# A change to a kernel

A Trainium2 kernel in Tile. Each change is traced through the code before it is run; then its result is given, and at the end why.

## The inputs

From the reference program:

~~~python
kernel_name = 'mk_prb_d2_jaxref_r8_2f1d19'
~~~

The reference program's inputs, by name, type and shape:

~~~text
L0_attn_x: float32 [8, 512, 128]
L0_attn_Wq: float32 [128, 128]
L0_attn_bq: float32 [128]
L0_attn_Wk: float32 [2, 128, 128]
L0_attn_bk: float32 [2, 128]
L0_attn_Wv: float32 [2, 128, 128]
L0_attn_bv: float32 [2, 128]
L0_attn_Wo: float32 [128, 128]
L0_attn_bo: float32 [128]
L0_attn_ln_g: float32 [128]
L0_attn_ln_b: float32 [128]
L0_ffn_router_w: float32 [8, 128]
L0_ffn_router_b: float32 [8]
L0_ffn_expert_w: float32 [8, 128, 128]
L0_ffn_expert_b: float32 [8, 128]
L1_attn_wq: float32 [128, 128]
L1_attn_wk: float32 [128, 128]
L1_attn_wv: float32 [128, 128]
L1_attn_wgq: float32 [128, 64]
L1_attn_wgk: float32 [128, 64]
L1_attn_wgv: float32 [128, 64]
L1_attn_r_out_w: float32 [64, 128]
L1_attn_gate_local_w: float32 [16, 8]
L1_attn_gate_remote_w: float32 [16, 8]
L1_attn_w_out: float32 [128, 128]
L1_ffn_gate_w: float32 [8, 128]
L1_ffn_w1: float32 [8, 128, 512]
L1_ffn_b1: float32 [8, 512]
L1_ffn_w2: float32 [8, 512, 128]
L1_ffn_b2: float32 [8, 128]
~~~

## The kernel

This version passes the check below. Parts that the changes do not touch are left out, as marked.

~~~python
from contextlib import ExitStack
import numpy as np
import concourse.bass as bass
import concourse.tile as tile
from concourse import mybir
from concourse._compat import with_exitstack
F32 = mybir.dt.float32
I32 = mybir.dt.int32
AF = mybir.ActivationFunctionType
ALU = mybir.AluOpType
AX = mybir.AxisListType
PSUM = bass.MemoryType.PSUM
DRAM = bass.MemoryType.DRAM
P = 128
B, N, C = 8, 512, 128
H, D = 16, 8
NT = N // P
E = 8
FF = 512
NFC = FF // P
W = 32
NB = N // W
NLAT = 64
LH, LC = 8, 64
CHUNK = N // NLAT
GB = 4
GT = GB * NT
TILES = (2 * GB * N + E * (P - 1)) // P
NEG = -1.0e30
SCALE = 1.0 / float(np.sqrt(np.float32(D)))
EPS = 1e-5
def _columns(widths):
    at, out = 0, {}
    for name, w in widths:
        out[name] = (at, at + w)
        at += w
    return out, at
_WCOL, _WN = _columns(
# ... lines 39 to 44 left out
_CCOL, _CN = _columns(
# ... lines 46 to 51 left out
def _constants():
    c = np.zeros((P, _CN), np.float32)
    p = np.arange(P)
    def put(name, a):
        lo, hi = _CCOL[name]
        c[: a.shape[0], lo:hi] = a.reshape(a.shape[0], hi - lo)
    put("ident", np.eye(P))
    put("heads", p[:, None] // D == p[None, :] // D)
    put("head16", p[:, None] // D == np.arange(H)[None, :])
    put("head4", (p[:, None] // D) % 4 == np.arange(4)[None, :])
    put("head8", np.arange(LC)[:, None] // D == np.arange(LH)[None, :])
    pair = 2 * np.arange(4)[None, :, None] + (p // NLAT)[:, None, None]
    put("gv", np.arange(LC)[None, None, :] // D == pair)
    i, j = (p % W)[:, None, None], np.arange(2 * W)[None, None, :]
    seen = (j > i) & (j <= i + W) & ((np.arange(NB // 2)[None, :, None] > 0) | (j >= W))
    put("lmask", np.where(seen, 0.0, NEG))
    pos = (np.arange(NT)[None, :] * P + p[:, None])[:, :, None]
    put("rmask", np.where(np.arange(NLAT)[None, None, :] <= pos // CHUNK, 0.0, NEG))
    put("first", np.broadcast_to(E - np.arange(E), (P, NT, E)))
    put("before", p[:, None] < p[None, :])
    put("iota", np.broadcast_to(p, (P, P)))
    put("part4", p[:, None] // NFC)
    put("chunk4", p[:, None] % NFC == np.arange(NFC)[None, :])
    put("token", np.arange(GT)[None, :] * P + p[:, None])
    return c
@with_exitstack
def two_layers_kernel(
    ctx: ExitStack,
    tc: tile.TileContext,
    x: bass.AP,
    wpack: bass.AP,
    cpack: bass.AP,
    bkv: bass.AP,
    router_b: bass.AP,
    expert_w: bass.AP,
    experts_b: bass.AP,
    r_out_w: bass.AP,
    w1: bass.AP,
    w2: bass.AP,
    out: bass.AP,
):
    nc = tc.nc
    const = ctx.enter_context(tc.tile_pool(name="const", bufs=1))
    io = ctx.enter_context(tc.tile_pool(name="io", bufs=2))
    keep = ctx.enter_context(tc.tile_pool(name="keep", bufs=2))
    work = ctx.enter_context(tc.tile_pool(name="work", bufs=2))
    small = ctx.enter_context(tc.tile_pool(name="small", bufs=2))
    dram = ctx.enter_context(tc.tile_pool(name="dram", bufs=4, space=DRAM))
    ps = ctx.enter_context(tc.tile_pool(name="ps", bufs=6, space=PSUM))
    ps_pv = ctx.enter_context(tc.tile_pool(name="ps_pv", bufs=1, space=PSUM))
    def load_x(b):
        t = io.tile([P, NT, C], F32, tag="x", name=f"x_{b}")
        nc.sync.dma_start(t, x[b].rearrange("(t p) c -> p t c", p=P))
        return t
    x_first = load_x(0)
    wsb = const.tile([P, _WN], F32, name="wsb")
    nc.sync.dma_start(wsb, wpack)
    csb = const.tile([P, _CN], F32, name="csb")
    nc.scalar.dma_start(csb, cpack)
    bkv_bc = const.tile([P, 4 * C], F32, name="bkv_bc")
    nc.sync.dma_start(bkv_bc, bkv.partition_broadcast(P))
    rb_bc = const.tile([P, E], F32, name="rb_bc")
    nc.sync.dma_start(rb_bc, router_b.partition_broadcast(P))
    we_sb = const.tile([P, E, C], F32, name="we_sb")
    nc.scalar.dma_start(we_sb, expert_w)
    eb_sb = const.tile([E, 2, C], F32, name="eb_sb")
    nc.sync.dma_start(eb_sb, experts_b)
    ro_sb = const.tile([LC, C], F32, name="ro_sb")
    nc.sync.dma_start(ro_sb, r_out_w)
    def wt(name):
        lo, hi = _WCOL[name]
        return wsb[:, lo:hi]
    def ct(name):
        lo, hi = _CCOL[name]
        return csb[:, lo:hi]
# ... lines 127 to 131 left out
    m_half = const.tile([P, NT], F32, name="m_half")
    nc.gpsimd.memset(m_half, -0.5)
    one = const.tile([P, 1], F32, name="one")
    nc.gpsimd.memset(one, 1.0)
    zero_b = const.tile([P, 1], F32, name="zero_b")
    nc.gpsimd.memset(zero_b, 0.0)
    zero = zero_b[:]
    ones = const.tile([P, P], F32, name="ones")
    nc.gpsimd.memset(ones, 1.0)
    wq0 = const.tile([P, C], F32, name="wq0")
    nc.vector.tensor_add(wq0, wt("q0"), ident)
    wkv0 = const.tile([P, 4, C], F32, name="wkv0")
# ... lines 144 to 149 left out
    bq_half = const.tile([P, 1], F32, name="bq_half")
    nc.vector.tensor_scalar_mul(bq_half, wt("bq"), 0.5)
    smask = const.tile([P, P], F32, name="smask")
    nc.vector.tensor_scalar_mul(smask, ct("heads"), 1.0 / (N * N))
    wgl = const.tile([P, 2, P], F32, name="wgl")
    nc.vector.tensor_scalar_mul(wgl[:, 0], ct("heads"), wt("gl"))
    nc.vector.tensor_scalar_mul(wgl[:, 1], ct("heads"), wt("gr"))
    wo1 = const.tile([P, C], F32, name="wo1")
    nc.vector.tensor_scalar_mul(wo1, wt("o1"), 0.5)
    hm8 = const.tile([LC, LH], F32, name="hm8")
    nc.vector.tensor_scalar_mul(hm8, ct("head8")[:LC], 1.0 / CHUNK)
    gvm = const.tile([P, 4, LC], F32, name="gvm")
# ... lines 162 to 164 left out
    b1r = const.tile([E * NFC, P], F32, name="b1r")
    def mm(o, lhsT, rhs, start=True, stop=True):
        nc.tensor.matmul(o, lhsT, rhs, start=start, stop=stop)
    def bank(name, parts=P):
        return ps.tile([parts, 512], F32, tag="bank", name=name)
# ... lines 170 to 172 left out
    def layernorm(dst, src, name):
        st = small.tile([P, NT, 6], F32, tag="st", name=f"st{name}")
        mv = small.tile([P, NT, 2], F32, tag="mv", name=f"mv{name}")
        for t in range(NT):
            nc.vector.bn_stats(st[:, t, :], src[:, t, :])
        for t in range(NT):
            nc.vector.bn_aggr(mv[:, t, :], st[:, t, :])
        ve = small.tile([P, NT], F32, tag="ve", name=f"ve{name}")
        nc.vector.tensor_scalar_add(ve, mv[:, :, 1], EPS)
        rstd = small.tile([P, NT], F32, tag="rstd", name=f"rstd{name}")
        nc.gpsimd.tensor_tensor(rstd, ve, m_half, ALU.pow)
        for t in range(NT):
            nc.vector.tensor_scalar(
                dst[:, t, :], src[:, t, :], mv[:, t, 0:1], rstd[:, t : t + 1],
                ALU.subtract, ALU.mult,
            )
    def transposed(src, name):
        tp = bank(f"tp{name}")
        for t in range(NT):
            nc.tensor.transpose(tp[:, t * P : (t + 1) * P], src[:, t, :], ident)
        return tp
    def inverse_norm(ss, shape, name):
        y = small.tile(shape, F32, tag="nr", name=f"nr{name}", bufs=1)
        t = small.tile(shape, F32, tag="nt", name=f"nt{name}", bufs=1)
# ... lines 197 to 199 left out
        for _ in range(3):
# ... lines 201 to 205 left out
        rn = small.tile(shape, F32, tag="rn", name=f"rn{name}")
        nc.vector.reciprocal(rn, t)
        return rn
    def gates(xT, wr, bias, name, picks=(None,), g=None):
        lp = bank(f"lp{name}")
        for t in range(NT):
            mm(lp[:, t * E : (t + 1) * E], xT[:, t * P : (t + 1) * P], wr)
        lpv = lp[:, : NT * E].rearrange("p (t e) -> p t e", e=E)
        sh = [P, NT, E]
        lg = small.tile(sh, F32, tag="lg", name=f"lg{name}")
        if bias is None:
            nc.vector.tensor_copy(lg, lpv)
        else:
            nc.vector.tensor_tensor(lg, lpv, bias.unsqueeze(1).to_broadcast(sh), ALU.add)
        def spread(a):
            return a.unsqueeze(2).to_broadcast(sh)
        def top_of(v, k, one_hot=None):
            mx = small.tile([P, NT], F32, tag=f"mx{k}", name=f"mx{k}{name}")
            nc.vector.tensor_reduce(mx, v, AX.X, ALU.max)
            eq = small.tile(sh, F32, tag=f"eq{k}", name=f"eq{k}{name}")
            nc.vector.tensor_tensor(eq, v, spread(mx), ALU.is_equal)
            nc.vector.tensor_tensor(eq, eq, first_pri, ALU.mult)
            pm = small.tile([P, NT], F32, tag=f"pm{k}", name=f"pm{k}{name}")
            nc.vector.tensor_reduce(pm, eq, AX.X, ALU.max)
            if one_hot is None:
                one_hot = small.tile(sh, F32, tag=f"oh{k}", name=f"oh{k}{name}")
            nc.vector.tensor_tensor(one_hot, eq, spread(pm), ALU.is_equal)
            return mx, one_hot
        mx, chosen = top_of(lg, 0, picks[0])
        ex = small.tile(sh, F32, tag="ex", name=f"ex{name}")
        nc.vector.tensor_tensor(ex, lg, spread(mx), ALU.subtract)
        nc.scalar.activation(ex, ex, AF.Exp, bias=zero)
        se = small.tile([P, NT], F32, tag="se", name=f"se{name}")
        nc.vector.tensor_reduce(se, ex, AX.X, ALU.add)
        rs = small.tile([P, NT], F32, tag="rse", name=f"rse{name}")
        nc.vector.reciprocal(rs, se)
        if len(picks) == 2:
            l2 = small.tile(sh, F32, tag="l2", name=f"l2{name}")
            nc.vector.scalar_tensor_tensor(l2, chosen, NEG, lg, ALU.mult, ALU.add)
            _, second = top_of(l2, 1, picks[1])
            both = small.tile(sh, F32, tag="both", name=f"both{name}")
            nc.vector.tensor_add(both, chosen, second)
            chosen = both
        if g is None:
            g = small.tile(sh, F32, tag="g", name=f"g{name}")
        nc.vector.tensor_mul(g, ex, chosen)
        nc.vector.tensor_tensor(g, g, spread(rs), ALU.mult)
        return g
    def gate_rows(g, name):
        gp = bank(f"gp{name}")
        for t in range(NT):
            nc.tensor.transpose(gp[:E, t * P : (t + 1) * P], g[:, t, :], ident)
        gT = keep.tile([E, N], F32, tag="gT", name=f"gT{name}")
        nc.scalar.copy(gT, gp[:E])
        return gT
    def spread_gate(gd, e, name):
        g = keep.tile([P, N], F32, tag="gbc", name=f"gbc{name}_{e}", bufs=4)
        nc.sync.dma_start(g, gd[e].partition_broadcast(P))
        return g
    def softmax(sps, mask, n, name):
        k = 512 // n
        sh = [P, k, n]
        sm = work.tile(sh, F32, tag="sm", name=f"sm{name}")
        nc.vector.tensor_tensor(sm, sps.rearrange("p (k n) -> p k n", n=n), mask, ALU.add)
        mx = small.tile([P, k], F32, tag="amx", name=f"amx{name}")
        nc.vector.tensor_reduce(mx, sm, AX.X, ALU.max)
        pe = work.tile(sh, F32, tag="pe", name=f"pe{name}", bufs=3)
        nc.gpsimd.tensor_tensor(
            pe, sm, mx.unsqueeze(2).to_broadcast(sh), ALU.subtract
        )
        nc.scalar.activation(pe, pe, AF.Exp, bias=zero, scale=SCALE)
        sd = small.tile([P, k], F32, tag="asd", name=f"asd{name}")
        nc.vector.tensor_reduce(sd, pe, AX.X, ALU.add)
        rd = small.tile([P, k], F32, tag="ard", name=f"ard{name}")
        nc.vector.reciprocal(rd, sd)
        pr = work.tile(sh, F32, tag="pr", name=f"pr{name}")
        nc.gpsimd.tensor_tensor(pr, pe, rd.unsqueeze(2).to_broadcast(sh), ALU.mult)
        return pr.rearrange("p k n -> p (k n)").rearrange("p (t q) -> p t q", q=P)
    middle, late = {}, {}
    x_rows = [dram.tile([GB * N, C], F32, tag="xr", name=f"x_rows_{h}", bufs=2) for h in range(B // GB)]
    y_rows = [dram.tile([TILES * P, C], F32, tag="yr", name=f"y_rows_{h}", bufs=2) for h in range(B // GB)]
    picked = [
        keep.tile([P, 2, GT, E], F32, tag="picked", name=f"picked_{h}") for h in range(B // GB)
    ]
    weight = [keep.tile([P, GT, E], F32, tag="weight", name=f"weight_{h}") for h in range(B // GB)]
    places = {}
    def layer0(b):
        nm = f"_{b}"
        x_sb = xs.pop(b)
        xn = work.tile([P, NT, C], F32, tag="tok", name="xn" + nm, bufs=6)
        layernorm(xn, x_sb, "a" + nm)
        yield
        tp = transposed(xn, "a" + nm)
        xT = keep.tile([P, N], F32, tag="xT", name="xT" + nm, bufs=1)
        nc.scalar.copy(xT, tp)
        yield
        kv = work.tile([P, NT, 4 * C], F32, tag="kv", name="kv" + nm, bufs=1)
        for t in range(NT):
            kp = bank(f"kp{nm}_{t}")
            mm(kp, xT[:, t * P : (t + 1) * P], wkv0.rearrange("p k c -> p (k c)"))
            nc.vector.tensor_tensor(kv[:, t, :], kp, bkv_bc, ALU.add)
        kk = kv[:, :, : 2 * C]
        k2 = work.tile([P, NT, 2 * C], F32, tag="k2", name="k2" + nm, bufs=1)
        nc.scalar.activation(k2, kk, AF.Tanh, bias=zero, scale=0.5)
        nc.vector.scalar_tensor_tensor(k2, k2, 1.0, kk, ALU.add, ALU.mult)
        ks = work.tile([P, NT, 2 * C], F32, tag="ks", name="ks" + nm, bufs=1)
        nc.scalar.activation(ks, k2, AF.Square, bias=one[:])
# ... lines 313 to 315 left out
        q2 = work.tile([P, N], F32, tag="tok", name="q2" + nm, bufs=6)
        nc.scalar.activation(q2, qp, AF.Tanh, bias=bq_half[:], scale=0.5)
        qx = work.tile([P, N], F32, tag="tok", name="qx" + nm, bufs=6)
        nc.vector.tensor_scalar_add(qx, qp, wt("bq"))
        nc.vector.scalar_tensor_tensor(q2, q2, 1.0, qx, ALU.add, ALU.mult)
        nc.vector.tensor_scalar_add(q2, q2, 1.0)
        qs = work.tile([P, N], F32, tag="tok", name="qs" + nm, bufs=6)
        nc.scalar.activation(qs, q2, AF.Square, bias=zero)
        yield
        g = gates(xT, wt("r0"), rb_bc[:], "0" + nm)
        yield
        k8 = "p t (h d) -> p (t h) d"
        ss = small.tile([P, NT * 2 * H], F32, tag="ss", name="ss" + nm, bufs=1)
        nc.vector.tensor_reduce(ss, ks.rearrange(k8, d=D), AX.X, ALU.add)
        rk = inverse_norm(ss, [P, NT * 2 * H], "k" + nm)
        nc.vector.scalar_tensor_tensor(
            ks.rearrange(k8, d=D), k2.rearrange(k8, d=D), 1.0,
            rk.unsqueeze(2).to_broadcast([P, NT * 2 * H, D]), ALU.add, ALU.mult,
        )
        gT = gate_rows(g, "0" + nm)
        gd = dram.tile([E, N], F32, tag="gd", name="gd" + nm)
        nc.sync.dma_start(gd, gT)
        yield
        np_ = bank("np" + nm)
        for t in range(NT):
            mm(np_[:, t * H : (t + 1) * H], qs[:, t * P : (t + 1) * P], ct("head16"))
        nq = small.tile([P, NT * H], F32, tag="nq", name="nq" + nm)
# ... lines 343 to 353 left out
        s0 = work.tile([P, C], F32, tag="s0", name="s0" + nm, bufs=1)
        nc.vector.tensor_mul(s0, sp[:, :C], smask)
        s01 = work.tile([P, C], F32, tag="s01", name="s01" + nm, bufs=1)
# ... lines 357 to 359 left out
        for t in range(NT):
            ts = slice(t * P, (t + 1) * P)
            mm(op[:, ts], q2[:, ts], s01)
        o = work.tile([P, NT, C], F32, tag="tok", name="o" + nm, bufs=6)
        nc.vector.tensor_tensor(
# ... lines 365 to 368 left out
        on = work.tile([P, NT, C], F32, tag="tok", name="on" + nm, bufs=6)
        layernorm(on, o, "b" + nm)
        yield
        rp = bank("rp" + nm)
        mm(rp, eb_sb[:, 0, :], gT, stop=False)
        for e in range(E):
            xg = work.tile([P, N], F32, tag="xg", name=f"xg{nm}_{e}")
            eng = nc.gpsimd if e % 2 else nc.vector
            eng.tensor_tensor(xg, xT, spread_gate(gd, e, "0" + nm), ALU.mult)
            mm(rp, we_sb[:, e, :], xg, start=False, stop=False)
            if e == 1:
                tp = transposed(on, "b" + nm)
                oT = work.tile([P, N], F32, tag="tok", name="oT" + nm, bufs=6)
                nc.vector.tensor_scalar(oT, tp, wt("ln_g"), wt("ln_b"), ALU.mult, ALU.add)
            yield
        mm(rp, wt("o0"), oT, start=False)
        rT = work.tile([P, NT, P], F32, tag="tok", name="rT" + nm, bufs=6)
        nc.scalar.activation(
            rT.rearrange("p t n -> p (t n)"), rp, AF.Identity, bias=wt("bo")
        )
        yield
        tp = transposed(rT, "c" + nm)
        x1 = keep.tile([P, NT, C], F32, tag="x1", name="x1" + nm, bufs=B)
        nc.vector.tensor_add(
# ... lines 393 to 395 left out
        xn2 = work.tile([P, NT, C], F32, tag="tok", name="xn2" + nm, bufs=6)
        layernorm(xn2, x1, "d" + nm)
        h, hb = divmod(b, GB)
        nc.sync.dma_start(
            x_rows[h][hb * N : (hb + 1) * N].rearrange("(t p) c -> p t c", p=P), xn2
        )
        yield
        tp = transposed(xn2, "d" + nm)
        x2p = keep.tile([P, W + N], F32, tag="x2p", name="x2p" + nm, bufs=4)
        nc.vector.memset(x2p[:, :W], 0.0)
        nc.scalar.copy(x2p[:, W:], tp)
        x2 = x2p[:, W:]
        yield
        ts = slice(hb * NT, (hb + 1) * NT)
        gates(
            x2, wt("r1"), None, "1" + nm, (picked[h][:, 0, ts], picked[h][:, 1, ts]),
            weight[h][:, ts],
        )
        middle[b] = (x1, x2p)
        yield
    def attention1(b):
        nm = f"_{b}"
# ... lines 418 to 422 left out
        qT = work.tile([P, N], F32, tag="qT", name="qT" + nm, bufs=1)
        nc.scalar.copy(qT, pj)
        qe = work.tile([P, NB, 4, W], F32, tag="qe", name="qe" + nm, bufs=1)
# ... lines 426 to 431 left out
        kT = work.tile([P, W + N], F32, tag="kT", name="kT" + nm, bufs=1)
# ... lines 433 to 437 left out
        pool = work.tile([P, 2, NLAT], F32, tag="pool", name="pool" + nm)
# ... lines 439 to 444 left out
        lq = work.tile([LC, N], F32, tag="lq", name="lq" + nm, bufs=1)
        nc.scalar.copy(lq, pj)
        lke = work.tile([LC, LH, NLAT], F32, tag="lke", name="lke" + nm, bufs=1)
# ... lines 448 to 453 left out
        vw = work.tile([P, 2, 4, C], F32, tag="vw", name="vw" + nm, bufs=1)
        for hf in range(2):
            pj = bank(f"vj{nm}_{hf}")
            for pr in range(4):
                for par in range(2):
# ... lines 459 to 462 left out
                    )
            nc.scalar.copy(vw[:, hf], pj.rearrange("p (a c) -> p a c", c=C))
        yield
        pj = bank("lv" + nm)
        mm(pj[:, :LC], pool[64:].rearrange("p a n -> p (a n)"), ident[64:, 64:])
        lve = work.tile([P, 4, LC], F32, tag="lve", name="lve" + nm, bufs=1)
# ... lines 469 to 471 left out
        gsb = work.tile([P, 2, N], F32, tag="gsb", name="gsb" + nm, bufs=1)
# ... lines 473 to 477 left out
        rem_p = ps_pv.tile([LC, N], F32, tag="pv", name="rem_p" + nm)
        aT = keep.tile([P, N], F32, tag="aT", name="aT" + nm, bufs=2)
        loc = work.tile([P, N], F32, tag="tok", name="loc" + nm, bufs=6)
        pvs = {}
        def scores(u):
            sps = bank(f"sc{nm}_{u}")
            if u < NT:
                mm(sps, lq[:, u * P : (u + 1) * P], lke.rearrange("p h n -> p (h n)"))
                return softmax(
                    sps, rmask[:, u : u + 1, :].to_broadcast([P, LH, NLAT]), NLAT, f"{nm}_{u}"
                )
            hf, r = divmod(u - NT, 4)
            rows = slice(32 * r, 32 * r + 32)
            for j in range(8):
                blk = 8 * hf + j
                mm(
                    sps[:, j * 64 : (j + 1) * 64],
                    qe[rows, blk].rearrange("p h q -> p (h q)"),
                    kT[rows, blk * W : (blk + 2) * W],
                )
            mask = lmask[:, 1:2, :].to_broadcast([P, 8, 2 * W]) if hf else lmask
            return softmax(sps, mask, 2 * W, f"{nm}_{u}")
        def turned(u, pr):
            tp = transposed(pr, f"u{nm}_{u}")
            pT = work.tile([P, 4, P], F32, tag="pT", name=f"pT{nm}_{u}", bufs=3)
            cp = nc.vector.tensor_copy if u % 2 else nc.scalar.copy
            cp(pT.rearrange("p a q -> p (a q)"), tp)
            return pT
        def values(u, pT):
            if u < NT:
                for hp in range(4):
                    mm(
                        rem_p[:, u * P : (u + 1) * P], lve[:, hp, :], pT[:, hp, :],
                        start=hp == 0, stop=hp == 3,
                    )
                if u == NT - 1:
                    rem = work.tile([LC, N], F32, tag="rem", name="rem" + nm, bufs=1)
                    nc.scalar.copy(rem, rem_p)
                    pj = bank("ro" + nm)
                    mm(pj, ro_sb, rem)
                    nc.vector.scalar_tensor_tensor(
                        aT, gsb[:, 1, :], 1.0, pj, ALU.add, ALU.mult
                    )
                return
            hf, r = divmod(u - NT, 4)
            rows = slice(32 * r, 32 * r + 32)
            if r == 0:
                pvs[hf] = ps_pv.tile([P, 2, 4, 4, W], F32, tag="pv", name=f"pv{nm}_{hf}")
            pv = pvs[hf]
            for a in range(4):
                for par in range(2):
                    half = slice(64 * par, 64 * par + 64)
                    mm(
                        pv[rows, par, a].rearrange("p h q -> p (h q)"),
                        vw[half, hf, a, rows], pT[half, a, :],
                    )
            if r < 3:
                return
            lv = loc[:, hf * 256 : (hf + 1) * 256].rearrange(
                "p (a r q) -> p a r q", r=2, q=W
            )
            for par in range(2):
                own = lv[:, :, par, :]
                nc.vector.tensor_scalar_mul(own, pv[:, par, :, 0, :], head4[:, 0:1])
                for hl in range(1, 4):
                    nc.vector.scalar_tensor_tensor(
                        own, pv[:, par, :, hl, :], head4[:, hl : hl + 1], own,
                        ALU.mult, ALU.add,
                    )
# ... lines 547 to 569 left out
    def route(h):
        nm = f"_{h}"
        pick, n2 = picked[h], 2 * GT
        m = small.tile([P, GT, E], F32, tag="m", name="m" + nm, bufs=1)
# ... lines 574 to 581 left out
        run = small.tile([P, 2, half + GT, E], F32, tag="run", name="run" + nm, bufs=1)
        nc.vector.memset(run[:, :, :half], 0.0)
        nc.vector.tensor_copy(run[:, 0, half:], tot[:, : GT * E].rearrange("p (t e) -> p t e", e=E))
        at, step = 0, 1
# ... lines 586 to 591 left out
        ni = small.tile([P, E], I32, tag="ni", name="ni" + nm, bufs=1)
        nc.vector.tensor_scalar_add(ni, run[:, at, half + GT - 1], float(P - 1))
        nc.vector.tensor_single_scalar(ni, ni, 7, ALU.arith_shift_right)
        upto = small.tile([P, 2, 4 + E], F32, tag="upto", name="upto" + nm, bufs=1)
# ... lines 596 to 603 left out
        base = small.tile([P, E], F32, tag="base", name="base" + nm, bufs=1)
        nc.vector.tensor_scalar_mul(base, upto[:, ut, 3 : 3 + E], float(P))
        yield
        past = small.tile([P, TILES, E], F32, tag="past", name="past" + nm, bufs=1)
# ... lines 608 to 612 left out
        own = small.tile([P, TILES], F32, tag="own", name="own" + nm, bufs=1)
        nc.vector.tensor_reduce(own, past, AX.X, ALU.add)
        nc.vector.tensor_scalar_min(own, own, float(E - 1))
        own_i = small.tile([1, TILES], I32, tag="own_i", name="own_i" + nm)
        nc.vector.tensor_copy(own_i, own[:1])
        ek = E * NFC
        oh = small.tile([ek, TILES], F32, tag="oh", name="oh" + nm, bufs=1)
        nc.vector.tensor_scalar(oh, own[:ek], ct("part4")[:ek], None, ALU.is_equal)
        ohk = small.tile([ek, NFC, TILES], F32, tag="ohk", name="ohk" + nm, bufs=1)
# ... lines 622 to 627 left out
        bias = small.tile([P, NFC, TILES], F32, tag="bias", name="bias" + nm)
        nc.scalar.copy(bias, bp[:, : NFC * TILES].rearrange("p (k j) -> p k j", j=TILES))
        yield
        pos = small.tile([P, GT, E], F32, tag="pos", name="pos" + nm, bufs=1)
# ... lines 632 to 639 left out
        both = small.tile(sh, F32, tag="pw", name="pw" + nm, bufs=1)
        nc.vector.tensor_tensor(both, pick, pos.unsqueeze(1).to_broadcast(sh), ALU.mult)
        place = small.tile([P, n2], F32, tag="place", name="place" + nm, bufs=1)
        nc.vector.tensor_reduce(place, both.rearrange("p a t e -> p (a t) e"), AX.X, ALU.add)
        place_i = small.tile([P, n2], I32, tag="place_i", name="place_i" + nm)
        nc.vector.tensor_copy(place_i, place)
        gw = small.tile([P, n2], F32, tag="gw", name="gw" + nm, bufs=1)
        both = small.tile(sh, F32, tag="pw", name="gpw" + nm, bufs=1)
        nc.vector.tensor_tensor(both, pick, weight[h].unsqueeze(1).to_broadcast(sh), ALU.mult)
        nc.vector.tensor_reduce(gw, both.rearrange("p a t e -> p (a t) e"), AX.X, ALU.add)
        ji = small.tile([P, n2], I32, tag="ji", name="ji" + nm, bufs=1)
        nc.vector.tensor_single_scalar(ji, place_i, 7, ALU.arith_shift_right)
        jf = small.tile([P, n2], F32, tag="jf", name="jf" + nm, bufs=1)
        nc.vector.tensor_copy(jf, ji)
        rf = small.tile([P, n2], F32, tag="rf", name="rf" + nm, bufs=1)
        nc.vector.scalar_tensor_tensor(rf, jf, -float(P), place, ALU.mult, ALU.add)
        yield
        inv = bank("inv" + nm)
        for q in range(n2 // NT):
            ts = slice(q * NT, (q + 1) * NT)
            ohr = work.tile([P, NT, P], F32, tag="tok", name=f"ohr{nm}_{q}", bufs=6)
            nc.vector.tensor_tensor(
                ohr, ct("iota").unsqueeze(1).to_broadcast([P, NT, P]),
                rf[:, ts].unsqueeze(2).to_broadcast([P, NT, P]), ALU.is_equal,
            )
            shj = [P, NT, TILES]
            ohj = small.tile(shj, F32, tag="ohj", name=f"ohj{nm}_{q}", bufs=1)
# ... lines 667 to 670 left out
            tw = small.tile([P, 2, NT, TILES], F32, tag="tw", name=f"tw{nm}_{q}", bufs=1)
            t0 = (q * NT) % GT
            nc.gpsimd.tensor_tensor(
                tw[:, 0], ohj, ct("token")[:, t0 : t0 + NT].unsqueeze(2).to_broadcast(shj), ALU.mult
            )
            nc.gpsimd.tensor_tensor(
                tw[:, 1], ohj, gw[:, ts].unsqueeze(2).to_broadcast(shj), ALU.mult
            )
            for t in range(NT):
                mm(
                    inv[:, : 2 * TILES].rearrange("p (a j) -> p a j", j=TILES),
                    ohr[:, t], tw[:, :, t],
                    start=q == 0 and t == 0, stop=q == n2 // NT - 1 and t == NT - 1,
                )
            yield
        token_i = small.tile([P, TILES], I32, tag="token_i", name="token_i" + nm)
        nc.vector.tensor_copy(token_i, inv[:, :TILES])
        scale = small.tile([P, TILES], F32, tag="scale", name="scale" + nm)
        nc.vector.tensor_copy(scale, inv[:, TILES : 2 * TILES])
        places[h] = (place_i, token_i, scale, bias, own_i)
        yield
    QUAD, AHEAD = 4, 2
    def experts1(h):
        nm = f"_{h}"
        place_i, token_i, scale, bias, own_i = places[h]
        ws, xgs, xts, hts = {}, {}, {}, {}
        def fetch(j):
            if j % QUAD == 0:
                n = min(QUAD, TILES - j)
                _, regs = nc.values_load_multi_w_load_instructions(
                    own_i[0:1, j : j + n], engines=(mybir.EngineType.SP,), min_val=0, max_val=E - 1,
                    skip_runtime_bounds_check_because="a count of experts, held under E on the chip",
                )
                fetch.regs = regs
            w = work.tile([P, 2 * FF], F32, tag="w12", name=f"w12{nm}_{j}", bufs=AHEAD + 1)
            e = bass.ds(fetch.regs[j % QUAD], 1)
            nc.sync.dma_start(w[:, :FF], w1[e].rearrange("e p f -> (e p) f"))
            nc.sync.dma_start(
                w[:, FF:].rearrange("p (k c) -> p k c", c=C),
                w2[e].rearrange("e (k p) c -> p (e k) c", p=P),
            )
            ws[j] = w
        def gather(q):
            js = range(q * QUAD, min((q + 1) * QUAD, TILES))
            if not len(js):
                return
            xg = work.tile([P, QUAD, C], F32, tag="xgt", name=f"xgt{nm}_{q}", bufs=2)
            for a, j in enumerate(js):
                nc.gpsimd.indirect_dma_start(
                    xg[:, a], None, x_rows[h],
                    bass.IndirectOffsetOnAxis(ap=token_i[:, j : j + 1], axis=0),
                )
            xgs[q] = xg
        def turn(q):
            if q not in xgs:
                return
            xg = xgs.pop(q)
            n = min(QUAD, TILES - q * QUAD)
            tp = bank(f"tpx{nm}_{q}")
            for a in range(n):
                nc.tensor.transpose(tp[:, a * P : (a + 1) * P], xg[:, a], ident)
            xt = work.tile([P, QUAD * P], F32, tag="xt", name=f"xt{nm}_{q}", bufs=2)
            nc.scalar.copy(xt[:, : n * P], tp[:, : n * P])
            xts[q] = xt
# ... lines 735 to 741 left out
        for j in range(TILES + 1):
            if j < TILES:
# ... lines 744 to 755 left out
                ht = work.tile([P, NFC, P], F32, tag="ht", name=f"ht{nm}_{j}", bufs=2)
# ... lines 757 to 762 left out
            if j:
# ... lines 764 to 771 left out
                if a == 0:
                    ys = work.tile([P, QUAD, C], F32, tag="ys", name=f"ys{nm}_{q}", bufs=2)
# ... lines 774 to 781 left out
    def output(b):
        nm = f"_{b}"
# ... lines 784 to 786 left out
        yg = work.tile([P, 2, NT, C], F32, tag="yg", name="yg" + nm, bufs=1)
        for a in range(2):
            for t in range(NT):
                col = a * GT + hb * NT + t
                nc.gpsimd.indirect_dma_start(
                    yg[:, a, t], None, y_rows[h],
                    bass.IndirectOffsetOnAxis(ap=place_i[:, col : col + 1], axis=0),
                )
        yield
        nc.gpsimd.tensor_tensor(yg[:, 0], yg[:, 0], yg[:, 1], ALU.add)
        nc.gpsimd.tensor_tensor(x1, x1, yg[:, 0], ALU.add)
        nc.sync.dma_start(out[b].rearrange("(t p) c -> p t c", p=P), x1)
        yield
    def load_next(b):
        xs[b] = load_x(b)
        yield
    xs = {0: x_first}
    plan = []
    def put(stage, arg, steps, begin, end):
        plan.append((stage, arg, steps, begin, end))
    L0, A1 = 56.0, 78.0
    for b in range(B):
        if b:
            put(load_next, b, 1, (b - 1) * L0, (b - 1) * L0 + 1)
        put(layer0, b, 21, b * L0, (b + 1) * L0 + 12)
        put(attention1, b, 21, L0 + 14 + b * A1, L0 + 14 + (b + 1) * A1 + 6)
    F0, F1 = GB * L0 + 14, B * L0 + 14
    put(route, 0, 14, F0, F0 + 20)
    put(experts1, 0, 2 * TILES + 2, F0 + 20, F1)
    put(route, 1, 14, F1, F1 + 20)
    put(experts1, 1, 2 * TILES + 2, F1 + 20, L0 + 14 + B * A1 - 10)
    for b in range(B):
        done = max(L0 + 14 + (b + 1) * A1 + 6, F1 if b < GB else L0 + 14 + B * A1 - 10) + 2
        put(output, b, 3, done, done + 20)
    events = sorted(
        (begin + (k + 0.5) / steps * (end - begin), n, k)
        for n, (_, _, steps, begin, end) in enumerate(plan)
        for k in range(steps)
    )
    running = {n: stage(arg) for n, (stage, arg, _, _, _) in enumerate(plan)}
    for _, n, k in events:
        last = k == plan[n][2] - 1
        if n in running and next(running[n], "done") == "done":
            del running[n]
        elif last:
            for _ in running.pop(n):
                pass
_OUTS = [((B, N, C), "float32")]
def _laid_out(i):
    np_ = {k: np.asarray(v) for k, v in i.items()}
    parts = {
        "q0": np_["L0_attn_Wq"].T,
        "kv0": np.concatenate([w.T for n in ("Wk", "Wv") for w in np_["L0_attn_" + n]], 1),
        "o0": np_["L0_attn_Wo"].T,
        "r0": np_["L0_ffn_router_w"].T,
        "q1": np_["L1_attn_wq"],
        "k1": np_["L1_attn_wk"],
        "v1": np_["L1_attn_wv"],
        "gq": np_["L1_attn_wgq"],
        "gkv": np.concatenate([np_["L1_attn_wgk"], np_["L1_attn_wgv"]], 1),
        "o1": np_["L1_attn_w_out"],
        "r1": np_["L1_ffn_gate_w"].T,
        "bq": np_["L0_attn_bq"].reshape(P, 1),
        "bo": np_["L0_attn_bo"].reshape(P, 1),
        "ln_g": np_["L0_attn_ln_g"].reshape(P, 1),
        "ln_b": np_["L0_attn_ln_b"].reshape(P, 1),
        "gl": np_["L1_attn_gate_local_w"].reshape(P, 1),
        "gr": np_["L1_attn_gate_remote_w"].reshape(P, 1),
        "b1": np_["L1_ffn_b1"].reshape(E * NFC, P).T,
    }
    return {
        "x": np_["L0_attn_x"],
        "wpack": np.concatenate([parts[n] for n in _WCOL], 1),
        "cpack": _constants(),
        "bkv": np.concatenate([np_["L0_attn_bk"].reshape(-1), np_["L0_attn_bv"].reshape(-1)]),
        "router_b": np_["L0_ffn_router_b"],
        "expert_w": np_["L0_ffn_expert_w"].transpose(2, 0, 1),
        "experts_b": np.stack([np_["L0_ffn_expert_b"], np_["L1_ffn_b2"]], 1),
        "r_out_w": np_["L1_attn_r_out_w"],
        "w1": np_["L1_ffn_w1"],
        "w2": np_["L1_ffn_w2"],
    }
def kernel(**inputs):
# ... lines 870 to 873 left out
    arrays, args = {}, []
    for name, a in _laid_out(inputs).items():
        a = np.ascontiguousarray(a)
        arrays[f"in_{name}_dram"] = a
        args.append(nc.dram_tensor(f"in_{name}_dram", a.shape, mybir.dt.from_np(a.dtype), kind="ExternalInput").ap())
    for i, (shape, dtype) in enumerate(_OUTS):
        dt = mybir.dt.from_np(np.dtype(dtype))
        args.append(nc.dram_tensor(f"out_{i}_dram", shape, dt, kind="ExternalOutput").ap())
# ... lines 882 to 886 left out
~~~

## The check

Each version is built for the chip and then run in the instruction-level simulator with its race detector on. The run must end, and the outputs must be finite and agree with the reference within bounds. A version can fail by a data race, a semaphore race, a deadlock, NaN or inf, wrong values, a read of memory that it has not written, or a refusal by the build. The simulator fills memory that was never written with NaN and refuses most reads of bytes that still belong to an earlier tile. Tile gives a tile its slot at its first write; tiles of one tag take their slots in the order in which the code first writes them, while other ready work may be reordered; a deadlock over slots is found when the kernel is built.

## Change 1, to the kernel above

~~~diff
--- before.py
+++ after.py
@@ -74,6 +74,211 @@
     put("chunk4", p[:, None] % NFC == np.arange(NFC)[None, :])
     put("token", np.arange(GT)[None, :] * P + p[:, None])
     return c
+class Op:
+    __slots__ = (
+        "engine", "emit", "uses", "time", "delay", "rank", "after", "before", "start", "end",
+        "missing", "opens", "claims", "index", "follows",
+    )
+class Recorder:
+    AHEAD = 60.0
+    ENGINES = {"tensor": "PE", "vector": "DVE", "scalar": "ACT", "gpsimd": "POOL", "sync": "SP"}
+    def __init__(self, nc):
+        self.nc = nc
+        self.ops, self.seen, self.tiles = [], {}, {}
+        self.stage = (0.0, 0.0)
+        self.marks = []
+        for name in self.ENGINES:
+            setattr(self, name, _Engine(self, name))
+    def begin(self, start, end):
+        self.marks.append((len(self.ops), start, end))
+    def add(self, engine, emit, writes, reads, time, delay):
+        op = Op()
+        op.engine, op.emit, op.time, op.delay = engine, emit, time, delay
+        op.index, op.follows = len(self.ops), None
+        op.uses = [(a, True) for a in writes] + [(a, False) for a in reads]
+        self.ops.append(op)
+    @staticmethod
+    def _box(ap):
+        t = ap.tensor
+        pairs = [tuple(p) for p in ap.ap]
+        if getattr(ap, "space", None) == DRAM or str(ap.space).endswith(bass.MemoryType.DRAM):
+            lo = ap.offset
+            return t, 0, 1, lo, lo + sum((n - 1) * s for s, n in pairs) + 1
+        pitch = int(np.prod(list(t.shape)[1:]))
+        p0, lo = divmod(ap.offset, pitch)
+        return t, p0, p0 + pairs[0][1], lo, lo + sum((n - 1) * abs(s) for s, n in pairs[1:]) + 1
+    def _links(self):
+        bounds = [m[0] for m in self.marks] + [len(self.ops)]
+        for (at, start, end), stop in zip(self.marks, bounds[1:]):
+            total = sum(op.time for op in self.ops[at:stop]) or 1.0
+            done = 0.0
+            for op in self.ops[at:stop]:
+                op.rank = start + (end - start) * done / total
+                done += op.time
+        log = {}
+        for op in self.ops:
+            op.after, op.before, op.opens = {}, [], []
+            if op.follows:
+                op.after[op.follows.index] = op.follows
+            for ap, write in op.uses:
+                t, p0, p1, lo, hi = self._box(ap)
+                past = log.setdefault(t.name, [])
+                if not past and getattr(t, "tag", None) is not None:
+                    op.opens.append(t)
+                kept = []
+                for entry in past:
+                    other, w, q0, q1, l, h = entry
+                    if (write or w) and other is not op and p0 < q1 and q0 < p1 and lo < h and l < hi:
+                        op.after[other.index] = other
+                        if write and p0 <= q0 and q1 <= p1 and lo <= l and h <= hi:
+                            continue
+                    kept.append(entry)
+                kept.append((op, write, p0, p1, lo, hi))
+                log[t.name] = kept
+                if getattr(t, "tag", None) is not None:
+                    users = self.tiles.setdefault(t.name, [t, []])[1]
+                    if not users or users[-1] is not op:
+                        users.append(op)
+                    earlier = users[:1]
+                    if t._space == PSUM and op.engine == "PE":
+                        earlier += [u for u in users[-2:-1] if u.engine == "PE"]
+                    for other in earlier:
+                        if other is not op:
+                            op.after[other.index] = other
+        for op in self.ops:
+            for other in op.after.values():
+                other.before.append(op)
+    def order(self):
+        self._links()
+        slots, holders = {}, {}
+        for t, users in self.tiles.values():
+            slots.setdefault(t.tag, [0.0] * (t.tag_meta.bufs or 1))
+        left = {name: len(users) for name, (t, users) in self.tiles.items()}
+        uses = {}
+        for name, (t, users) in self.tiles.items():
+            for op in users:
+                uses.setdefault(op.index, []).append(t)
+        promised = {}
+        for op in self.ops:
+            op.claims = list(op.opens)
+            for t in op.opens:
+                if t._space == PSUM:
+                    for user in self.tiles[t.name][1]:
+                        op.claims += [c for c in user.opens if c not in op.claims]
+        queues = {}
+        for op in sorted(self.ops, key=lambda op: (op.rank, op.index)):
+            for t in op.opens:
+                if t._space != PSUM:
+                    queues.setdefault(t.tag, []).append(t.name)
+        at_head = {tag: 0 for tag in queues}
+        by_rank = sorted(self.ops, key=lambda op: (op.rank, op.index))
+        oldest = 0
+        free = dict.fromkeys(("PE", "DVE", "ACT", "POOL", "SP"), 0.0)
+        ready = {e: [] for e in free}
+        for op in self.ops:
+            op.missing = len(op.after)
+            op.start, op.end = 0.0, None
+            if not op.missing:
+                ready[op.engine].append(op)
+        out = []
+        while len(out) < len(self.ops):
+            best = None
+            while by_rank[oldest].end is not None:
+                oldest += 1
+            limit = by_rank[oldest].rank + self.AHEAD
+            for e, ops in ready.items():
+                pick = None
+                for op in ops:
+                    if op.rank > limit:
+                        continue
+                    at = op.start
+                    for t in op.claims:
+                        if t.name in promised:
+                            if t in op.opens:
+                                at = max(at, promised[t.name])
+                        elif slots[t.tag] and (
+                            t.tag not in queues or queues[t.tag][at_head[t.tag]] == t.name
+                        ):
+                            at = max(at, min(slots[t.tag]))
+                        else:
+                            at = None
+                            break
+                    if at is None:
+                        continue
+                    key = (max(at, free[e]), op.rank, op.index)
+                    if pick is None or key < pick[0]:
+                        pick = (key, op)
+                if pick is not None and (best is None or pick[0] < best[0]):
+                    best = pick
+            if best is None:
+                raise RuntimeError("no instruction can begin: too few buffers")
+            (at, _, _), op = best
+            e = op.engine
+            ready[e].remove(op)
+            for t in op.claims:
+                if t.name not in promised:
+                    promised[t.name] = min(slots[t.tag])
+                    slots[t.tag].remove(promised[t.name])
+                    if t.tag in queues:
+                        at_head[t.tag] += 1
+            op.start, op.end = at, at + op.time
+            free[e] = op.end
+            for t in uses.get(op.index, ()):
+                left[t.name] -= 1
+                holders[t.name] = max(holders.get(t.name, 0.0), op.end + op.delay)
+                if not left[t.name]:
+                    slots[t.tag].append(holders[t.name])
+            for other in op.before:
+                lag = 0.0 if other.engine == e and op.delay < 1.0 else op.delay
+                other.start = max(other.start, op.end + lag)
+                other.missing -= 1
+                if not other.missing:
+                    ready[other.engine].append(other)
+            out.append(op)
+        return out
+    def emit(self, tc):
+        order = self.order()
+        self.span = max(op.end for op in order)
+        with tc.manual_schedule():
+            for op in order:
+                op.emit()
+class _Engine:
+    def __init__(self, recorder, name):
+        self._r, self._name = recorder, name
+    def __getattr__(self, method):
+        r, name = self._r, self._name
+        call = getattr(getattr(r.nc, name), method)
+        def record(*args, **kwargs):
+            aps = [a for a in (*args, *kwargs.values()) if isinstance(a, bass.AP)]
+            aps += [
+                a.ap for a in (*args, *kwargs.values()) if isinstance(a, bass.IndirectOffsetOnAxis)
+            ]
+            time, delay = _duration(name, method, aps)
+            r.add(r.ENGINES[name], lambda: call(*args, **kwargs), aps[:1], aps[1:], time, delay)
+        return record
+def _duration(engine, method, aps):
+    def free(ap):
+        return int(np.prod(list(ap.shape)[1:]))
+    out = free(aps[0])
+    if "dma" in method:
+        size = 4e-6 * int(np.prod(list(aps[0].shape)))
+        return (1.0, 2.4) if engine == "gpsimd" else (0.07, 2.2 + 5.0 * size)
+    if engine == "tensor":
+        if method == "transpose":
+            return 0.11, 0.2
+        return 2 * max(0.00084 * free(aps[2]), 0.05 + 0.00047 * free(aps[1])), 0.2
+    n = max([out] + [free(a) for a in aps[1:2]])
+    if engine == "scalar":
+        return (0.18 if method == "copy" else 0.27) + 0.00083 * n, 0.08
+    if engine == "gpsimd":
+        if n < 8:
+            return 1.05, 0.08
+        return 0.05 + 0.0022 * n, 0.08
+    if method == "reciprocal":
+        return 0.15 + 0.0062 * n, 0.06
+    sbuf = all(bass.MemoryType.PSUM not in str(a.space) for a in aps)
+    fast = sbuf and method in ("tensor_scalar", "tensor_scalar_mul", "tensor_scalar_add", "tensor_copy", "memset")
+    return 0.155 + (0.00055 if fast else 0.00104) * n, 0.06
 @with_exitstack
 def two_layers_kernel(
     ctx: ExitStack,
@@ -90,7 +295,8 @@
     w2: bass.AP,
     out: bass.AP,
 ):
-    nc = tc.nc
+    nc = Recorder(tc.nc)
+    nc.begin(0.0, 0.0)
     const = ctx.enter_context(tc.tile_pool(name="const", bufs=1))
     io = ctx.enter_context(tc.tile_pool(name="io", bufs=2))
     keep = ctx.enter_context(tc.tile_pool(name="keep", bufs=2))
@@ -259,7 +465,7 @@
         nc.scalar.copy(gT, gp[:E])
         return gT
     def spread_gate(gd, e, name):
-        g = keep.tile([P, N], F32, tag="gbc", name=f"gbc{name}_{e}", bufs=4)
+        g = keep.tile([P, N], F32, tag="gbc", name=f"gbc{name}_{e}", bufs=3)
         nc.sync.dma_start(g, gd[e].partition_broadcast(P))
         return g
     def softmax(sps, mask, n, name):
@@ -292,7 +498,7 @@
     def layer0(b):
         nm = f"_{b}"
         x_sb = xs.pop(b)
-        xn = work.tile([P, NT, C], F32, tag="tok", name="xn" + nm, bufs=6)
+        xn = work.tile([P, NT, C], F32, tag="xn", name="xn" + nm, bufs=1)
         layernorm(xn, x_sb, "a" + nm)
         yield
         tp = transposed(xn, "a" + nm)
@@ -313,13 +519,13 @@
         yield
         qp = bank("qp" + nm)
         mm(qp, wq0, xT)
-        q2 = work.tile([P, N], F32, tag="tok", name="q2" + nm, bufs=6)
+        q2 = work.tile([P, N], F32, tag="q2", name="q2" + nm, bufs=1)
         nc.scalar.activation(q2, qp, AF.Tanh, bias=bq_half[:], scale=0.5)
-        qx = work.tile([P, N], F32, tag="tok", name="qx" + nm, bufs=6)
+        qx = work.tile([P, N], F32, tag="qx", name="qx" + nm, bufs=1)
         nc.vector.tensor_scalar_add(qx, qp, wt("bq"))
         nc.vector.scalar_tensor_tensor(q2, q2, 1.0, qx, ALU.add, ALU.mult)
         nc.vector.tensor_scalar_add(q2, q2, 1.0)
-        qs = work.tile([P, N], F32, tag="tok", name="qs" + nm, bufs=6)
+        qs = work.tile([P, N], F32, tag="qs", name="qs" + nm, bufs=1)
         nc.scalar.activation(qs, q2, AF.Square, bias=zero)
         yield
         g = gates(xT, wt("r0"), rb_bc[:], "0" + nm)
@@ -360,29 +566,29 @@
         for t in range(NT):
             ts = slice(t * P, (t + 1) * P)
             mm(op[:, ts], q2[:, ts], s01)
-        o = work.tile([P, NT, C], F32, tag="tok", name="o" + nm, bufs=6)
+        o = work.tile([P, NT, C], F32, tag="xn", name="o" + nm, bufs=1)
         nc.vector.tensor_tensor(
             o.rearrange("p t (h d) -> p (t h) d", d=D),
             op.rearrange("p (h d) -> p h d", d=D),
             rq.unsqueeze(2).to_broadcast([P, NT * H, D]), ALU.mult,
         )
-        on = work.tile([P, NT, C], F32, tag="tok", name="on" + nm, bufs=6)
+        on = work.tile([P, NT, C], F32, tag="qx", name="on" + nm, bufs=1)
         layernorm(on, o, "b" + nm)
         yield
         rp = bank("rp" + nm)
         mm(rp, eb_sb[:, 0, :], gT, stop=False)
         for e in range(E):
-            xg = work.tile([P, N], F32, tag="xg", name=f"xg{nm}_{e}")
+            xg = work.tile([P, N], F32, tag=f"xg{e % 2}", name=f"xg{nm}_{e}", bufs=1)
             eng = nc.gpsimd if e % 2 else nc.vector
             eng.tensor_tensor(xg, xT, spread_gate(gd, e, "0" + nm), ALU.mult)
             mm(rp, we_sb[:, e, :], xg, start=False, stop=False)
             if e == 1:
                 tp = transposed(on, "b" + nm)
-                oT = work.tile([P, N], F32, tag="tok", name="oT" + nm, bufs=6)
+                oT = work.tile([P, N], F32, tag="oT", name="oT" + nm, bufs=1)
                 nc.vector.tensor_scalar(oT, tp, wt("ln_g"), wt("ln_b"), ALU.mult, ALU.add)
             yield
         mm(rp, wt("o0"), oT, start=False)
-        rT = work.tile([P, NT, P], F32, tag="tok", name="rT" + nm, bufs=6)
+        rT = work.tile([P, NT, P], F32, tag="qs", name="rT" + nm, bufs=1)
         nc.scalar.activation(
             rT.rearrange("p t n -> p (t n)"), rp, AF.Identity, bias=wt("bo")
         )
@@ -393,7 +599,7 @@
             x1.rearrange("p t c -> p (t c)"), x_sb.rearrange("p t c -> p (t c)"), tp
         )
         yield
-        xn2 = work.tile([P, NT, C], F32, tag="tok", name="xn2" + nm, bufs=6)
+        xn2 = work.tile([P, NT, C], F32, tag="oT", name="xn2" + nm, bufs=1)
         layernorm(xn2, x1, "d" + nm)
         h, hb = divmod(b, GB)
         nc.sync.dma_start(
@@ -477,7 +683,7 @@
         yield
         rem_p = ps_pv.tile([LC, N], F32, tag="pv", name="rem_p" + nm)
         aT = keep.tile([P, N], F32, tag="aT", name="aT" + nm, bufs=2)
-        loc = work.tile([P, N], F32, tag="tok", name="loc" + nm, bufs=6)
+        loc = work.tile([P, N], F32, tag="loc", name="loc" + nm, bufs=1)
         pvs = {}
         def scores(u):
             sps = bank(f"sc{nm}_{u}")
@@ -499,7 +705,7 @@
             return softmax(sps, mask, 2 * W, f"{nm}_{u}")
         def turned(u, pr):
             tp = transposed(pr, f"u{nm}_{u}")
-            pT = work.tile([P, 4, P], F32, tag="pT", name=f"pT{nm}_{u}", bufs=3)
+            pT = work.tile([P, 4, P], F32, tag=f"pT{u % 2}", name=f"pT{nm}_{u}", bufs=2)
             cp = nc.vector.tensor_copy if u % 2 else nc.scalar.copy
             cp(pT.rearrange("p a q -> p (a q)"), tp)
             return pT
@@ -657,7 +863,7 @@
         inv = bank("inv" + nm)
         for q in range(n2 // NT):
             ts = slice(q * NT, (q + 1) * NT)
-            ohr = work.tile([P, NT, P], F32, tag="tok", name=f"ohr{nm}_{q}", bufs=6)
+            ohr = work.tile([P, NT, P], F32, tag="ohr", name=f"ohr{nm}_{q}", bufs=1)
             nc.vector.tensor_tensor(
                 ohr, ct("iota").unsqueeze(1).to_broadcast([P, NT, P]),
                 rf[:, ts].unsqueeze(2).to_broadcast([P, NT, P]), ALU.is_equal,
@@ -693,22 +899,29 @@
     def experts1(h):
         nm = f"_{h}"
         place_i, token_i, scale, bias, own_i = places[h]
-        ws, xgs, xts, hts = {}, {}, {}, {}
+        ws, xgs, xts, hts, numbers = {}, {}, {}, {}, {}
         def fetch(j):
             if j % QUAD == 0:
                 n = min(QUAD, TILES - j)
-                _, regs = nc.values_load_multi_w_load_instructions(
-                    own_i[0:1, j : j + n], engines=(mybir.EngineType.SP,), min_val=0, max_val=E - 1,
-                    skip_runtime_bounds_check_because="a count of experts, held under E on the chip",
-                )
-                fetch.regs = regs
+                number = own_i[0:1, j : j + n]
+                def load(q=j // QUAD):
+                    _, numbers[q] = tc.nc.values_load_multi_w_load_instructions(
+                        number, engines=(mybir.EngineType.SP,), min_val=0, max_val=E - 1,
+                        skip_runtime_bounds_check_because="a count of experts, held under E on the chip",
+                    )
+                nc.add("SP", load, [], [number], 1.5, 0.0)
+                fetch.last = nc.ops[-1]
             w = work.tile([P, 2 * FF], F32, tag="w12", name=f"w12{nm}_{j}", bufs=AHEAD + 1)
-            e = bass.ds(fetch.regs[j % QUAD], 1)
-            nc.sync.dma_start(w[:, :FF], w1[e].rearrange("e p f -> (e p) f"))
-            nc.sync.dma_start(
-                w[:, FF:].rearrange("p (k c) -> p k c", c=C),
-                w2[e].rearrange("e (k p) c -> p (e k) c", p=P),
-            )
+            first, second = w[:, :FF], w[:, FF:].rearrange("p (k c) -> p k c", c=C)
+            def load_first():
+                e = bass.ds(numbers[j // QUAD][j % QUAD], 1)
+                tc.nc.sync.dma_start(first, w1[e].rearrange("e p f -> (e p) f"))
+            def load_second():
+                e = bass.ds(numbers[j // QUAD][j % QUAD], 1)
+                tc.nc.sync.dma_start(second, w2[e].rearrange("e (k p) c -> p (e k) c", p=P))
+            for move, to in ((load_first, first), (load_second, second)):
+                nc.add("SP", move, [to], [], 0.1, 3.0)
+                nc.ops[-1].follows = fetch.last
             ws[j] = w
         def gather(q):
             js = range(q * QUAD, min((q + 1) * QUAD, TILES))
@@ -801,36 +1014,26 @@
         xs[b] = load_x(b)
         yield
     xs = {0: x_first}
-    plan = []
-    def put(stage, arg, steps, begin, end):
-        plan.append((stage, arg, steps, begin, end))
+    def put(stage, arg, begin, end):
+        nc.begin(begin, end)
+        for _ in stage(arg):
+            pass
     L0, A1 = 56.0, 78.0
     for b in range(B):
         if b:
-            put(load_next, b, 1, (b - 1) * L0, (b - 1) * L0 + 1)
-        put(layer0, b, 21, b * L0, (b + 1) * L0 + 12)
-        put(attention1, b, 21, L0 + 14 + b * A1, L0 + 14 + (b + 1) * A1 + 6)
+            put(load_next, b, (b - 1) * L0, (b - 1) * L0 + 1)
+        put(layer0, b, b * L0, (b + 1) * L0 + 12)
     F0, F1 = GB * L0 + 14, B * L0 + 14
-    put(route, 0, 14, F0, F0 + 20)
-    put(experts1, 0, 2 * TILES + 2, F0 + 20, F1)
-    put(route, 1, 14, F1, F1 + 20)
-    put(experts1, 1, 2 * TILES + 2, F1 + 20, L0 + 14 + B * A1 - 10)
+    put(route, 0, F0, F0 + 20)
+    put(route, 1, F1, F1 + 20)
+    for b in range(B):
+        put(attention1, b, L0 + 14 + b * A1, L0 + 14 + (b + 1) * A1 + 6)
+    put(experts1, 0, F0 + 20, F1)
+    put(experts1, 1, F1 + 20, L0 + 14 + B * A1 - 10)
     for b in range(B):
         done = max(L0 + 14 + (b + 1) * A1 + 6, F1 if b < GB else L0 + 14 + B * A1 - 10) + 2
-        put(output, b, 3, done, done + 20)
-    events = sorted(
-        (begin + (k + 0.5) / steps * (end - begin), n, k)
-        for n, (_, _, steps, begin, end) in enumerate(plan)
-        for k in range(steps)
-    )
-    running = {n: stage(arg) for n, (stage, arg, _, _, _) in enumerate(plan)}
-    for _, n, k in events:
-        last = k == plan[n][2] - 1
-        if n in running and next(running[n], "done") == "done":
-            del running[n]
-        elif last:
-            for _ in running.pop(n):
-                pass
+        put(output, b, done, done + 20)
+    nc.emit(tc)
 _OUTS = [((B, N, C), "float32")]
 def _laid_out(i):
     np_ = {k: np.asarray(v) for k, v in i.items()}
~~~

### Trace

1. Hunks in order.
- `Op`, `Recorder`, `_Engine`, `_duration` are new. They record each call with its APs, list-schedule the operations and emit them under `tc.manual_schedule()`.
- `nc` becomes `Recorder(tc.nc)`.
- `gbc` goes from 4 buffers to 3.
- The shared tag `tok` (6 slots of 2 KiB) is split into `xn`, `q2`, `qx`, `qs`, `oT`, `loc` and `ohr`, one buffer each. `o` shares `xn`, `on` shares `qx`, `rT` shares `qs`, `xn2` shares `oT`.
- `xg` becomes `xg0`/`xg1`, one buffer each. `pT` (3) becomes `pT0`/`pT1`, two each.
- `fetch` defers the register load and the two weight DMAs.
- The interleaved generators become whole stages, each with a rank interval, followed by `nc.emit(tc)`.

2. Space per partition: `tok` gives back 12 KiB and the seven tags take 14. `gbc` gives back 2, `xg` is even, `pT` adds 2. The net growth is 2 KiB. The total cannot be formed because `_WCOL` and `_CCOL` are partly left out. PSUM is unchanged: 6 banks in `ps`, and `pv` of 2\*4\*4\*32\*4 = 4096 bytes, two banks; eight in all.

3. Does recording keep every true dependency? `record` takes `aps[:1]` as the write and the rest as reads, including `IndirectOffsetOnAxis.ap`. Printed calls put the destination first: `matmul(o, lhsT, rhs)`, `tensor_scalar(dst, ...)`, `dma_start(t, ...)`. In-place calls such as `q2, q2, 1.0, qx` appear as write and read. Keyword operands (`bias=bq_half[:]`) are collected. Bare tiles such as `m_half` must count as `bass.AP`. The passing code calls `.rearrange` and `.unsqueeze` on bare tiles, which is consistent with that but does not prove it.

4. Is `_box` conservative? For SBUF, `divmod(ap.offset, pitch)` with pitch the product of the free dimensions gives partition and column. For `own_i[0:1, 36:39]` the pitch is 39 and the offset 36, giving partition 0, columns 36 to 39. Broadcast steps of 0 add nothing to the extent. `x2p[:, W:]` gives columns 32 to 544, apart from the memset of 0 to 32. DRAM boxes are flat: `x_rows[h][hb*N:(hb+1)*N]` spans 512\*128 elements, and a gather names the whole of `x_rows[h]`, so it follows all four writes.

5. Can dropping a log entry lose an edge? `continue` discards an entry only just after `op.after[other.index] = other`. Later users then meet the new writer, so order is kept transitively. Even a strided write whose bounding box overstates its coverage is safe, as the edge to the old entry exists.

6. Accumulation groups. The `rp` bank takes `eb_sb` with start, eight `we_sb` products, then `wt("o0")` with stop. Each writes the same box, so write-after-write edges chain all ten. For `rem_p`, `start=hp == 0` clears bits over the bank, so groups of different `u` must not interleave. `users[-2:-1]` with engine PE links each matmul to the preceding PE user, even on disjoint columns. Groups u=0, 1, 2, 3 stay whole. `inv` has 64 matmuls on one box, chained likewise.

7. Could a tile be written before its slot is free, or wait for ever? A slot returns to `slots[t.tag]` only when `left` reaches zero, meaning every user is already in `out`. A later opener is emitted after all users of the tile it replaces, so its wait points backwards in emission order. That excludes a slot cycle in what Tile receives.

8. Can `order()` itself stop with "too few buffers"? A PSUM opener also claims what its users open; two tiles of one tag in one claim list would never both be at the queue head. Bank `qp` leads to `q2` and `qx`, now separate tags. Bank `tp` of `on` leads to `oT`. Bank `inv` leads to `token_i` and `scale`. Each `sc` bank leads to one `sm`. `pv` leads to `loc`. No printed bank opens two of one tag; some banks in attention1 are left out.

9. Single-buffer sharing: `o_b` opens `xn` after `xn_b` was last read by the transposes feeding `xT`, and `op` depends on those. `on_b` opens `qx` after `qx_b` fed `q2`. `rT_b` opens `qs` after the norm matmuls. `xn2_b` opens `oT` after the `wt("o0")` matmul. Each release is an ancestor of the next open.

10. Across batches, `layer0(0)` ranks 0 to 68 and `layer0(1)` 56 to 124. The next `qs` lies a modest fraction into its stage, near the previous `rT`. With the previous `rT` ahead in the queue it works, since its chain does not need the next `qs`. `x2p` has 4 slots: `x2p_4` (late in 224 to 292) waits for attention1(0), ranked 70 to 154. `x2p_7` waits for attention1(3), which ends at 388, before 460. The `AHEAD` limit of 60 always admits the oldest operation.

11. Stage order in Python: `layer0(b)` follows `load_next(b)`, which fills `xs[b]`. `route(0)` and `route(1)` run after all eight layers, so `picked`, `weight` and `middle` exist. `experts1` finds `places[h]`, and `output` comes last. Producers precede consumers in the log.

12. `fetch`: TILES = (4096+1016)//128 = 39, so loads occur at j = 0, 4, ..., 36, the last with n = 3. `q=j // QUAD` is bound as a default; `number`, `j`, `first` and `second` belong to that call of `fetch`. At j=0, 17 and 38 the moves read `numbers[0][0]`, `numbers[4][1]` and `numbers[9][2]`. Is the load always emitted first? `nc.ops[-1].follows = fetch.last` enters `op.after`, so yes. The load of `own_i` reads a box written by `tensor_copy(own_i, own[:1])`, so it follows that write.

13. Loads do not wait for `w12` slots, so several may run early. A rank window of 60 in a stage of 204 for 39 tiles covers about 12 tiles, roughly 16 values live on SP against about 4 to 8 before. The Trainium skill does not say how many registers an engine has; this remains a modest risk.

14. Memory without a log: weights and inputs are only read. `gd` has tag entries, so its broadcast reads follow `dma_start(gd, gT)`. Where DMAs must be ordered, Trainium's DMA page asks for a completion wait; Tile still derives those from the emitted order.

15. Weighing: no printed line loses an edge or recycles a slot early. Unseen parts include lines of attention1, experts1, inverse_norm, kernel, layer0, output and route, and how `manual_schedule` behaves. The riskiest new access is the deferred weight DMA through `numbers[j // QUAD][j % QUAD]`, closed by `nc.ops[-1].follows = fetch.last`. What remains is a build refusal through registers, space or a claim list. The forecast is a pass.

Verdict before the run: it passes the check (chance of passing: 72 in 100).

### Result

The version passed the check. It also gave the right result on a Trainium2 chip.

## Why change 1 passed

A near version deadlocked:

~~~text
DeadlockException: Deadlock detected!
Tile gbc0_1_4_263 (needed by I-2948, InstDMACopy from kernel.py::251) is waiting for a slot of tag 'gbc' of pool 'keep' (bufs=3); all of that tag's slots are held by gbc0_1_0_253, gbc0_1_2_259, gbc0_1_3_261.
Tile sc_0_8_1045 (needed by I-2827, InstMatmult from kernel.py::251) is waiting for a slot of tag 'bank' of pool 'ps' (bufs=6); all of that tag's slots are held by rp_1_251, sc_0_2_988, sc_0_4_1006, sc_0_5_1015, sc_0_6_1026, sc_0_7_1036.
If the tiles on a line above must be live at the same time, raise bufs= for their tag or give some of them another tag.
  line 1079, in kernel: with _tile.TileContext(nc) as tc:
~~~

From that version to this one:

~~~diff
--- before.py
+++ after.py
@@ -140,4 +140,10 @@
                     if not users or users[-1] is not op:
                         users.append(op)
+                    earlier = users[:1]
+                    if t._space == PSUM and op.engine == "PE":
+                        earlier += [u for u in users[-2:-1] if u.engine == "PE"]
+                    for other in earlier:
+                        if other is not op:
+                            op.after[other.index] = other
         for op in self.ops:
             for other in op.after.values():
~~~

`Recorder.order` charges a tile's slot when its opener is picked, or earlier, when `op.claims` takes it at the opener of a PSUM tile whose user opens it; `op.opens.append(t)` goes to the first recorded user. For this to match Tile, which gives a slot at the first write emitted, every other user must come out after that opener.

Overlap alone does not ensure it. In `scores`, the eight matmuls write disjoint columns, `sps[:, j * 64 : (j + 1) * 64]`, so their boxes never meet. The line `earlier = users[:1]`, entered into `op.after`, ties each of them to the opener. `users[-2:-1]` further chains neighbouring PE users of a PSUM tile.

The near version lacks both. A later matmul of a score bank could be emitted while the opener, and thus the claim, was still pending. Tile would then take a slot that the recorder thought free. The message fits: `sc_0_8_1045` is refused by an `InstMatmult`, with all six `bank` slots held by `rp_1_251` and five other score banks. `gbc0_1_4_263` waits too, with three `gbc` tiles held. Likely `rp_1_251` cannot finish without that gate, and the gate tiles' readers sit behind work that needs banks; the message does not print that part. No run separates the two added edges.

The deciding rule comes from the recorder's code and the stated first-write slot rule; the message confirms the exhausted slots.

The trace in hindsight. The forecast was right. Step 7 decided it, but only in part: it showed that later openers follow the replaced tile's users, and never asked what puts a tile's own opener before its other users. `users[:1]` is not mentioned; step 6 covered only `users[-2:-1]`, and for accumulation.

Step 6 is false at "`inv` has 64 matmuls": `n2` is 2\*16 = 32, so 8 values of `q` times 4 of `t` give 32.

The pass settles the doubts over registers (step 13), space (step 2) and claim lists (step 8) for the build. Step 8 left some attention1 banks unseen, and step 3 guessed that bare tiles count as `bass.AP`. The chip run gave the right result.

To carry over. When a kernel is given its own list scheduler that charges a slot at a tile's first recorded use, check that every other use, including writes to disjoint columns, has an edge to that first one.
